# A change to a kernel

A Trainium2 kernel in Tile. Each change is traced through the code before it is run; then its result is given, and at the end why.

## The inputs

The reference program's inputs, by name, type and shape:

~~~text
L0_attn_x: float32 [8, 512, 256]
L0_attn_conv_w: float32 [256, 1, 3]
L0_attn_maa_x: float32 [256]
L0_attn_maa_w: float32 [256]
L0_attn_maa_k: float32 [256]
L0_attn_maa_v: float32 [256]
L0_attn_maa_r: float32 [256]
L0_attn_maa_g: float32 [256]
L0_attn_maa_w1: float32 [256, 160]
L0_attn_maa_w2: float32 [5, 32, 256]
L0_attn_time_decay: float32 [256]
L0_attn_decay_w1: float32 [256, 64]
L0_attn_decay_w2: float32 [64, 256]
L0_attn_Wr: float32 [256, 256]
L0_attn_Wk: float32 [256, 256]
L0_attn_Wv: float32 [256, 256]
L0_attn_Wg: float32 [256, 256]
L0_attn_Wo: float32 [256, 256]
L0_attn_ln_w: float32 [256]
L0_attn_ln_b: float32 [256]
L0_attn_gate_w: float32 [256, 256]
L0_attn_gate_b: float32 [256]
L0_ffn_Wg: float32 [8, 256]
L0_ffn_W1: float32 [8, 704, 256]
L0_ffn_W2: float32 [8, 704, 256]
L0_ffn_W3: float32 [8, 256, 704]
L1_attn_norm1_w: float32 [256]
L1_attn_norm2_w: float32 [256]
L1_attn_g_wq: float32 [256, 256]
L1_attn_g_kv_down: float32 [256, 64]
L1_attn_g_k_up: float32 [64, 64]
L1_attn_g_v_up: float32 [64, 64]
L1_attn_g_wo: float32 [256, 256]
L1_attn_l_wq: float32 [256, 256]
L1_attn_l_wk: float32 [256, 64]
L1_attn_l_wv: float32 [256, 64]
L1_attn_l_wo: float32 [256, 256]
L1_ffn_router_w: float32 [16, 256]
L1_ffn_correction_bias: float32 [16]
L1_ffn_gate_w: float32 [16, 256, 64]
L1_ffn_up_w: float32 [16, 256, 64]
L1_ffn_down_w: float32 [16, 64, 256]
L1_ffn_shared_gate_w: float32 [512, 256]
L1_ffn_shared_up_w: float32 [512, 256]
L1_ffn_shared_down_w: float32 [256, 512]
~~~

## The kernel

This version passes the check below. Parts that the changes do not touch are left out, as marked.

~~~python
from contextlib import ExitStack
import numpy as np
import concourse.bass as bass
import concourse.tile as tile
from concourse import mybir
from concourse._compat import with_exitstack
F32 = mybir.dt.float32
I32 = mybir.dt.int32
AF = mybir.ActivationFunctionType
ALU = mybir.AluOpType
AX = mybir.AxisListType
PSUM = bass.MemoryType.PSUM
DRAM = bass.MemoryType.DRAM
P = 128
B, T, D = 8, 512, 256
NC = D // P
NT = T // P
H = 16
HD = 16
PAD = 2
E0, H0 = 8, 704
NJ0 = H0 // P
CH = 256
NS = CH // P
TOP0 = 2
NCH = B * T * TOP0 // CH + E0 - 1
NSLOT = NCH * CH
NTT = B * NT
GU0 = (2 * NJ0 + 1) * NC * P
DN0 = (NJ0 + 1) * D
# ... lines 31 to 37 left out
VECS = (
    "conv0", "conv1", "conv2", "maa_x", "maa_w", "maa_k", "maa_v", "maa_r", "maa_g",
    "time_decay", "ln_w", "ln_b", "gate_b", "norm1_w", "norm2_w",
)
VEC = {n: i for i, n in enumerate(VECS)}
_C = {}
_at = 0
for _n, _w in (
    ("ident", P), ("take", 32 + 24), ("mean", P), ("center", P), ("tri8", E0 * E0),
    ("before", P), ("fresh", E0 * NTT), ("full", T * B // CH), ("chunk", NCH), ("part", 1),
    ("tri16", E1 * E1), ("tri4", G1 * G1), ("causal", P), ("band", P + WIN),
    ("cos_g", NT * HD), ("sin_g", NT * HD), ("cos_l", NT * HD), ("sin_l", NT * HD),
# ... lines 50 to 54 left out
def constants():
# ... lines 56 to 58 left out
    def put(name, a):
        lo, hi = _C[name]
        out[:, lo:hi] = np.broadcast_to(np.asarray(a, f).reshape(-1, hi - lo), (P, hi - lo))
    put("ident", p == q)
    put("take", np.arange(32 + 24)[None, :] == 24 + p // HD)
    block = (p % 8 == q % 8).astype(f) / HD
    put("mean", block)
    put("center", (p == q).astype(f) - block)
# ... lines 67 to 69 left out
    put("fresh", np.arange(E0 * NTT)[None, :] % NTT != 0)
    put("full", np.arange(T * B // CH)[None, :] * CH)
    put("chunk", np.arange(NCH)[None, :])
# ... lines 73 to 76 left out
    for s, base in (("g", 1000000.0), ("l", 10000.0)):
        inv = f(1.0) / f(base) ** (np.arange(0, HD, 2, dtype=f) / f(HD))
        ang = np.arange(T, dtype=f)[:, None] * inv[None, :]
        cos = np.repeat(np.cos(ang), 2, axis=1)
        sin = np.stack([-np.sin(ang), np.sin(ang)], axis=-1).reshape(T, HD)
        for name, a in ((f"cos_{s}", cos), (f"sin_{s}", sin)):
            put(name, a.reshape(NT, P, HD).transpose(1, 0, 2).reshape(P, NT * HD))
    pick = (np.arange(E1)[:, None] == np.arange(E1 * H1)[None, :] // H1).astype(f)
    return out, pick
def by_value():
    row = np.arange(D)
    c, g, s, hh = row // P, row % P // 32, row % 32 // 8, row % 8
    return c * P + hh * HD + 4 * s + g
def bc(ap, axis, n):
    shape = list(ap.shape)
    shape.insert(axis, n)
# ... lines 93 to 106 stand in the diff
    vec_e, act_e, pool_e, pe = nc.vector, nc.scalar, nc.gpsimd, nc.tensor
    const = ctx.enter_context(tc.tile_pool(name="const", bufs=1))
    stream = ctx.enter_context(tc.tile_pool(name="stream", bufs=1, space=DRAM))
    small = ctx.enter_context(tc.tile_pool(name="small", bufs=2))
    cst = const.tile([P, FIRST_L1], F32, name="cst")
    act_e.dma_start(cst, a["cst"][:, :FIRST_L1])
    C = {n: cst[:, lo:hi] for n, (lo, hi) in _C.items() if hi <= FIRST_L1}
    ident = C["ident"]
    vecs = const.tile([P, len(VECS), NC], F32, name="vecs")
    act_e.dma_start(vecs, a["vecs"])
    wg0 = const.tile([P, NC, E0], F32, name="wg0")
    act_e.dma_start(wg0, a["wg0"])
    def V(name, c):
        return vecs[:, VEC[name], c : c + 1]
# ... lines 121 to 123 left out
    after = [stream.tile([T, D], F32, name=f"after{b}", tag=f"after{b}") for b in range(B)]
    outs = stream.tile([NSLOT, D], F32, name="outs")
    slot = [const.tile([P, NTT], I32, name=f"slot{i}", tag=f"slot{i}") for i in range(2)]
    wslot = [const.tile([P, NTT], F32, name=f"wslot{i}", tag=f"wslot{i}") for i in range(2)]
    mhalf = const.tile([P, NT * (H + KVH)], F32, name="mhalf")
    pool_e.memset(mhalf, -0.5)
    geps = const.tile([P, 1], F32, name="geps")
    vec_e.memset(geps, 1e-05 * 8.0**2)
    def rsqrt(o, x, n):
        pool_e.tensor_tensor(o, x, mhalf[:, :n], ALU.pow)
    def layer_norm(dst, src, tag):
# ... lines 135 to 140 left out
        vec_e.tensor_scalar(rs, mv[:, :, 1], 1e-05, None, ALU.add)
# ... lines 142 to 146 left out
    def chosen(dst, s, n, k, tri, tmp, tag, tags=None):
        rows = s.shape[1]
        tags = tags or (f"gt{n}", f"eq{n}")
        gt = tmp.tile([P, rows, n, n], F32, tag=tags[0], name=f"gt{n}_{tag}", bufs=1)
        eq = tmp.tile([P, rows, n, n], F32, tag=tags[1], name=f"eq{n}_{tag}", bufs=1)
        other, own = bc(s, 2, n), bc(s, 3, n)
        vec_e.tensor_tensor(gt, other, own, ALU.is_gt)
        vec_e.tensor_tensor(eq, other, own, ALU.is_equal)
        vec_e.tensor_tensor(
            eq.rearrange("p r i j -> p r (i j)"), eq.rearrange("p r i j -> p r (i j)"),
            bc(tri, 1, rows), ALU.mult,
        )
        vec_e.tensor_tensor(gt, gt, eq, ALU.add)
        vec_e.tensor_reduce(dst, gt, AX.X, ALU.add)
        vec_e.tensor_scalar(dst, dst, float(k), None, ALU.is_lt)
    def hidden_tile(xT, w, pool, hpool, tag):
        g = pool.tile([P, T], F32, tag="gu", name=f"g_{tag}")
        for c in range(NC):
            pe.matmul(g, w[:, 0, c * P : (c + 1) * P], xT[c], start=c == 0, stop=c == NC - 1)
        u = pool.tile([P, T], F32, tag="gu", name=f"u_{tag}")
        for c in range(NC):
            pe.matmul(u, w[:, 1, c * P : (c + 1) * P], xT[c], start=c == 0, stop=c == NC - 1)
        h = hpool.tile([P, T], F32, tag="h", name=f"h_{tag}")
        act_e.activation(h, g, AF.Silu)
# ... lines 171 to 185 stand in the diff
        m1w = keep.tile([P, NC, 160], F32, name="m1w")
        act_e.dma_start(m1w, a["maa_w1"])
        m2a = keep.tile([P, D], F32, name="m2a")
        act_e.dma_start(m2a, a["maa_w2"][0:P])
        m2b = keep.tile([96, D], F32, name="m2b")
        act_e.dma_start(m2b[64:, :], a["maa_w2"][P : P + 32])
        dw1 = keep.tile([P, NC, 64], F32, name="dw1")
        act_e.dma_start(dw1, a["decay_w1"])
        dw2 = keep.tile([64, D], F32, name="dw2")
        act_e.dma_start(dw2, a["decay_w2"])
        score = keep.tile([P, NTT, E0], F32, name="score")
        pick0 = keep.tile([P, NTT, E0], F32, name="pick0")
        slots = dram.tile([NSLOT, D], F32, name="slots", bufs=1)
        lines = [dram.tile([D, T], F32, name=f"xnT{b}", tag=f"xnT{b}", bufs=1) for b in range(B)]
        xns = [ex.tile([P, NT, D], F32, name=f"xn{b}", tag=f"xn{b}", bufs=1) for b in range(B)]
        def clear_slots():
            zero = rw.tile([P, D], F32, tag="t5a", name="zero")
            vec_e.memset(zero, 0.0)
            n = NSLOT // P
# ... lines 205 to 230 stand in the diff
            yield
        wrow = keep.tile([P, NCH], I32, name="wrow")
        def place():
            def tmp(shape, name, tag=None):
                return rw.tile(shape, F32, tag=tag or name, name=name, bufs=2 if tag == "gn" else 1)
            def flat(x):
                return x.rearrange("p t e -> p (t e)")
# ... lines 238 to 244 stand in the diff
            vec_e.tensor_copy(cnt, ps[:, 1, :].rearrange("p (t e) -> p e t", e=E0))
            vec_e.tensor_tensor_scan(
                out=flat(upto), data0=C["fresh"], data1=flat(cnt), initial=0.0,
                op0=ALU.mult, op1=ALU.add,
            )
            nf = T * B // CH
            over = tmp([P, E0, nf], "over", "gn")
            vec_e.tensor_tensor(over, bc(upto[:, :, NTT - 1], 2, nf), bc(C["full"], 1, E0), ALU.is_gt)
            ch, chto = tmp([P, E0], "ch"), tmp([P, E0], "chto")
            vec_e.tensor_reduce(ch, over, AX.X, ALU.add)
            vec_e.tensor_tensor_scan(
                out=chto, data0=one[:, :E0], data1=ch, initial=0.0, op0=ALU.mult, op1=ALU.add
            )
            past = tmp([P, NCH, E0], "past", "x")
            vec_e.tensor_tensor(past, bc(C["chunk"], 2, E0), bc(chto, 1, NCH), ALU.is_ge)
            own = tmp([P, NCH], "own")
            vec_e.tensor_reduce(own, past, AX.X, ALU.add)
            vec_e.tensor_scalar(own, own, float(E0 - 1), float(P), ALU.min, ALU.mult)
            vec_e.tensor_scalar(own, own, C["part"], None, ALU.add)
            vec_e.tensor_copy(wrow, own)
            vec_e.tensor_tensor(chto, chto, ch, ALU.subtract)
            vec_e.tensor_scalar(chto, chto, float(CH), None, ALU.mult)
            vec_e.tensor_tensor(upto, upto, cnt, ALU.subtract)
            vec_e.tensor_tensor(upto, upto, bc(chto, 2, NTT), ALU.add)
            pos = tmp([P, NTT, E0], "pos", "gn")
            vec_e.tensor_tensor(
                pos, ps[:, 0, :].rearrange("p (t e) -> p t e", e=E0),
                upto.rearrange("p e t -> p t e"), ALU.add,
            )
            at, low, high = tmp([P, NTT, E0], "at", "gt8"), tmp([P, NTT], "low"), tmp([P, NTT], "high")
            vec_e.tensor_scalar(at, pos, -1.0, float(NSLOT), ALU.mult, ALU.add)
            vec_e.tensor_tensor(at, at, pick0, ALU.mult)
            vec_e.tensor_reduce(low, at, AX.X, ALU.max)
            vec_e.tensor_scalar(low, low, -1.0, float(NSLOT), ALU.mult, ALU.add)
            vec_e.tensor_copy(slot[0], low)
            vec_e.tensor_tensor(at, pos, pick0, ALU.mult)
            vec_e.tensor_reduce(high, at, AX.X, ALU.max)
            vec_e.tensor_copy(slot[1], high)
            vec_e.tensor_tensor(at, pos, bc(high, 2, E0), ALU.is_equal)
            vec_e.tensor_tensor(at, at, pick0, ALU.mult)
            vec_e.tensor_tensor(pos, pick0, at, ALU.subtract)
# ... lines 286 to 356 stand in the diff
            pool_e.memset(xnT[:, :, 0:PAD], 0.0)
            pool_e.memset(xnT[:, :, PAD + T :], 0.0)
            nc.sync.dma_start(
# ... lines 360 to 365 stand in the diff
                return rw.tile([P, NC, T], F32, tag=tag, name=f"{tag}_{b}", bufs=bufs)
            def bank(name):
                return ps_rw.tile([P, T], F32, tag="rw", name=f"{name}_{b}")
            def project(w, xs, co, name):
                ps = bank(name)
                for c in range(NC):
                    pe.matmul(
                        ps, wmix[:, w, c, co * P : (co + 1) * P], xs[c],
                        start=c == 0, stop=c == NC - 1,
                    )
                return ps
            dx = big("dx", 1)
            for c in range(NC):
                o = dx[:, c, :]
# ... lines 380 to 392 stand in the diff
                vec_e.scalar_tensor_tensor(t, dxs[c], V("maa_x", c), xT[c], ALU.mult, ALU.add)
                xxx.append(t)
# ... lines 395 to 411 stand in the diff
                    if f < 4:
                        rows = slice(32 * f, 32 * f + 32)
# ... lines 414 to 560 stand in the diff
        hpool = l1.enter_context(tc.tile_pool(name="h1", bufs=8))
        ps_gu = l1.enter_context(tc.tile_pool(name="ps_gu1", bufs=2, space=PSUM))
        ps_sc = l1.enter_context(tc.tile_pool(name="ps_sc", bufs=4, space=PSUM))
        ps_o = l1.enter_context(tc.tile_pool(name="ps_o", bufs=1, space=PSUM))
        ps_m = l1.enter_context(tc.tile_pool(name="ps_m", bufs=1, space=PSUM))
        cst1 = keep.tile([P, NCONST - FIRST_L1], F32, name="cst1")
        act_e.dma_start(cst1, a["cst"][:, FIRST_L1:])
        for n, (lo, hi) in _C.items():
            if lo >= FIRST_L1:
                C[n] = cst1[:, lo - FIRST_L1 : hi - FIRST_L1]
        gq = keep.tile([P, NC, D], F32, name="gq")
        act_e.dma_start(gq, a["g_wq"])
        gdown = keep.tile([P, NC, 64], F32, name="gdown")
# ... lines 574 to 592 left out
        pool_e.memset(kpad, 0.0)
        def bank(name):
            return ps_m.tile([P, T], F32, tag="m", name=name)
        def transposed(src, name, outs):
            for c in range(NC):
                ps = bank(f"{name}{c}")
# ... lines 599 to 602 left out
                outs(c, ps)
        def rms_scale(x, name):
            sq = at.tile([P, NT, D], F32, tag="t2", name=f"sq_{name}")
            act_e.activation(sq, x, AF.Square)
            rs = small.tile([P, NT], F32, tag="rms", name=f"rms_{name}")
            vec_e.tensor_reduce(rs, sq, AX.X, ALU.add)
            vec_e.tensor_scalar(rs, rs, 1.0 / D, 1e-06, ALU.mult, ALU.add)
            rsqrt(rs, rs, NT)
            return rs
        def attention(x, xT, rs, window, name):
            NH = H + KVH
            qk = at.tile([P, NT, NH * HD], F32, tag="qk", name=f"qk_{name}")
            va = at.tile([P, NT, KVH, 32], F32, tag="va", name=f"va_{name}")
            pool_e.memset(va[:, :, :, HD : HD + 1], 1.0)
            pool_e.memset(va[:, :, :, HD + 1 :], 0.0)
            if not window:
                latT = at.tile([64, T], F32, tag="latT", name=f"latT_{name}")
                ps = bank(f"lat_{name}")
                for c in range(NC):
                    pe.matmul(
                        ps[:64, :], gdown[:, c, :], xT[:, c, :], start=c == 0, stop=c == NC - 1
                    )
                act_e.copy(latT, ps[:64, :])
            for t in range(NT):
                ps = bank(f"qkv{t}_{name}")
                cols = slice(t * P, (t + 1) * P)
                wq = lqkv if window else gq
                n = D + P if window else D
                for c in range(NC):
                    pe.matmul(
                        ps[:, :n], xT[:, c, cols], wq[:, c, :], start=c == 0, stop=c == NC - 1
# ... lines 634 to 637 left out
                act_e.activation(qk[:, t, :], ps[:, : NH * HD], AF.Copy, scale=sc)
                act_e.activation(
                    va[:, t, :, :HD],
                    ps[:, NH * HD : D + P].rearrange("p (h d) -> p h d", d=HD), AF.Copy, scale=sc,
                )
            s = "l" if window else "g"
            cos = C[f"cos_{s}"].rearrange("p (n d) -> p n d", d=HD)
            sin = C[f"sin_{s}"].rearrange("p (n d) -> p n d", d=HD)
            qk4 = qk.rearrange("p n (h d) -> p n h d", d=HD)
            t1 = at.tile([P, NT, NH, HD], F32, tag="t1", name=f"t1_{name}")
            t2 = at.tile([P, NT, NH, HD], F32, tag="t2", name=f"t2_{name}")
            vec_e.tensor_tensor(t1, qk4, bc(cos, 2, NH), ALU.mult)
            for i in range(2):
                vec_e.tensor_tensor(
                    t2[:, :, :, i::2], qk4[:, :, :, 1 - i :: 2], bc(sin[:, :, i::2], 2, NH),
                    ALU.mult,
                )
            vec_e.tensor_tensor(t1, t1, t2, ALU.add)
            sq = at.tile([P, NT, NH, HD], F32, tag="t2", name=f"sqk_{name}")
            act_e.activation(sq, t1, AF.Square)
            rn = at.tile([P, NT, NH], F32, tag="rn", name=f"rn_{name}")
            vec_e.tensor_reduce(rn, sq, AX.X, ALU.add)
            vec_e.tensor_scalar(rn, rn, 1.0 / HD, 1e-06, ALU.mult, ALU.add)
# ... lines 661 to 663 left out
            vec_e.tensor_tensor(
                qn.rearrange("p n (h d) -> p n h d", d=HD), t1[:, :, :H, :],
                bc(rn[:, :, :H], 3, HD), ALU.mult,
            )
            for odd in range(2):
                view = kpad[:, :, odd, :].rearrange("p n (k w) -> p n k w", w=4 * HD)
                for rep in range(2):
                    at0 = rep * 2 * HD + odd * HD
                    vec_e.tensor_tensor(
                        view[:, :, :, at0 : at0 + HD], t1[:, :, H:, :], bc(rn[:, :, H:], 3, HD),
# ... lines 674 to 676 left out
            transposed(qn, f"qT_{name}", lambda c, ps: act_e.copy(qT[:, c, :], ps))
            kT = []
            for odd in range(2):
                kt = at.tile([P, NC, T], F32, tag=f"kT{odd}", name=f"kT{odd}_{name}", bufs=2)
                transposed(
                    kpad[:, :, odd, :], f"kT{odd}_{name}",
                    lambda c, ps, kt=kt: vec_e.tensor_copy(kt[:, c, :], ps),
                )
                kT.append(kt)
# ... lines 686 to 689 left out
            mask = C["band" if window else "causal"]
            for c in range(NC):
                for odd in range(2):
                    o = ps_o.tile([P, T], F32, tag="o", name=f"o{c}{odd}_{name}")
                    for kts in units:
                        tag = f"{c}{odd}{kts[0]}_{name}"
# ... lines 696 to 702 left out
                        for kt, n, a0 in zip(kts, ns, ats):
                            q0 = kt * P
                            for i in range(4):
                                rows = slice(32 * i, 32 * i + 32)
                                pe.matmul(
                                    scs[i][:, a0 : a0 + n], kT[odd][rows, c, q0 : q0 + P],
                                    qT[rows, c, q0 : q0 + n], start=a0 == 0,
                                    stop=True, skip_group_check=True,
                                )
                        for i in range(4):
                            act_e.activation(pt[:, i, :end], scs[i][:, :end], AF.Exp, scale=0.25)
                        if window:
                            for n, a0 in zip(ns, ats):
                                vec_e.tensor_tensor(
                                    pt[:, :, a0 : a0 + n], pt[:, :, a0 : a0 + n],
                                    bc(mask[:, :n], 1, 4), ALU.mult,
                                )
                        else:
                            for a0 in ats:
                                vec_e.tensor_tensor(
                                    pt[:, :, a0 : a0 + P], pt[:, :, a0 : a0 + P], bc(mask, 1, 4),
                                    ALU.mult,
                                )
                        for kt, n, a0 in zip(kts, ns, ats):
# ... lines 727 to 734 left out
                    oT = at.tile([P, T], F32, tag="latT", name=f"oT{c}{odd}_{name}")
                    act_e.copy(oT, o)
                    ps = bank(f"oq{c}{odd}_{name}")
# ... lines 738 to 740 left out
                    rec = small.tile([P, NT, 4], F32, tag="rec", name=f"rec{c}{odd}_{name}")
                    vec_e.reciprocal(rec, oq[:, :, :, HD])
                    vec_e.tensor_tensor(
                        att6[:, :, c, :, odd, :], bc(rec, 3, HD), oq[:, :, :, :HD], ALU.mult
                    )
            attT = at.tile([P, NC, T], F32, tag="qn", name=f"attT_{name}")
            transposed(att, f"attT_{name}", lambda c, ps: act_e.copy(attT[:, c, :], ps))
            wo = lo_w if window else go
            for t in range(NT):
                ps = bank(f"wo{t}_{name}")
# ... lines 751 to 755 left out
                vec_e.tensor_tensor(x[:, t, :], x[:, t, :], ps[:, :D], ALU.add)
        def route(b, xT):
            ps = bank(f"lg_{b}")
            for t in range(NT):
                for c in range(NC):
                    pe.matmul(
                        ps[:, t * E1 : (t + 1) * E1], xT[:, c, t * P : (t + 1) * P], rtw[:, c, :],
                        start=c == 0, stop=c == NC - 1,
                    )
            def rt(n, tag):
                return at.tile([P, NT, n], F32, tag=tag, name=f"{tag}_{b}")
            s, sb, sel = rt(E1, "rs"), rt(E1, "rsb"), rt(E1, "rsel")
            gsel, gs = rt(G1, "rg"), rt(G1, "rgs")
            act_e.activation(s.rearrange("p n e -> p (n e)"), ps[:, : NT * E1], AF.Sigmoid)
            vec_e.tensor_tensor(sb, s, bc(cbias, 1, NT), ALU.add)
            def groups(x):
                return x.rearrange("p n (g e) -> p (n g) e", g=G1)
            chosen(groups(sel), groups(sb), E1 // G1, 2, C["tri4"], at, f"g{b}")
# ... lines 774 to 793 left out
        def ffn(b, xT, cT, acc):
            xs = [xT[:, c, :] for c in range(NC)]
            hs = []
            for j in range(NF1):
                h = hidden_tile(xs, w1[j], ps_gu, hpool, f"1_{b}_{j}")
                if j < NR1:
                    ps = ps_gu.tile([P, T], F32, tag="gu", name=f"cb_{b}_{j}")
# ... lines 801 to 803 left out
                if j % 6 == 5:
                    lo = j - 5
                    for t in range(NT):
                        y = ps_gu.tile([P, T], F32, tag="gu", name=f"y1_{b}_{j}_{t}")[:, :D]
# ... lines 808 to 813 left out
        def after_layer0(b):
            acc = at.tile([P, NT, D], F32, tag="acc", name=f"acc{b}", bufs=2)
            nc.sync.dma_start(acc, tokens(after[b]))
            for t in range(NT):
                n = b * NT + t
                for i in range(2):
                    y = at.tile([P, D], F32, tag="y0", name=f"y0_{n}_{i}", bufs=4)
                    pool_e.indirect_dma_start(
                        out=y, out_offset=None, in_=outs,
                        in_offset=bass.IndirectOffsetOnAxis(ap=slot[i][:, n : n + 1], axis=0),
# ... lines 824 to 828 left out
        for b in range(B):
# ... lines 830 to 833 left out
            xT = at.tile([P, NC, T], F32, tag="xT", name=f"xT_{b}", bufs=2)
            xg = at.tile([P, NC, T], F32, tag="xg", name=f"xg_{b}")
            def both(c, ps, xT=xT, xg=xg):
# ... lines 837 to 853 left out
def layouts(i):
    def rows(w):
        return np.ascontiguousarray(w.reshape(NC, P, -1).transpose(1, 0, 2))
    def hidden(gate, up, down):
        n = down.shape[0] // P
        cut = [w.reshape(NC, P, n, P).transpose(2, 1, 0, 3).reshape(n, P, D) for w in (gate, up)]
        return np.stack([*cut, down.reshape(n, P, D)], axis=2)
    def experts(gate, up, down):
        def cut(w, lo, hi):
            return w[:, lo:hi].reshape(E0, hi - lo, NC, P).transpose(0, 3, 2, 1)
        parts = []
        for j in range(NJ0):
            for w in (gate, up):
                parts.append(cut(w, j * P, (j + 1) * P).reshape(E0, P, D))
        half = [cut(w, NJ0 * P, H0) for w in (gate, up)]
        parts.append(np.concatenate(half, axis=3).reshape(E0, P, D))
        d = np.zeros((E0, NJ0 + 1, P, D), np.float32)
        dT = down.transpose(0, 2, 1)
        d[:, :NJ0] = dT[:, : NJ0 * P].reshape(E0, NJ0, P, D)
        d[:, NJ0, 64:] = dT[:, NJ0 * P :]
        dn = d.transpose(0, 2, 1, 3).reshape(E0 * P, DN0)
        return np.concatenate(parts, axis=2).reshape(E0 * P, GU0), dn
# ... lines 876 to 888 left out
    gu, dn = experts(f0["W1"], f0["W2"], f0["W3"])
# ... lines 890 to 938 left out
~~~

## The check

Each version is built for the chip and then run in the instruction-level simulator with its race detector on. The run must end, and the outputs must be finite and agree with the reference within bounds. A version can fail by a data race, a semaphore race, a deadlock, NaN or inf, wrong values, a read of memory that it has not written, or a refusal by the build. The simulator fills memory that was never written with NaN and refuses most reads of bytes that still belong to an earlier tile. Tile gives a tile its slot at its first write; tiles of one tag take their slots in the order in which the code first writes them, while other ready work may be reordered; a deadlock over slots is found when the kernel is built.

## Change 1, to the kernel above

~~~diff
--- before.py
+++ after.py
@@ -93,14 +93,18 @@
     return ap.unsqueeze(axis).to_broadcast(shape)
 def tokens(x):
     return x.rearrange("(n p) d -> p n d", p=P)
-def weave(lead, n, *sides):
-    for i in range(n):
-        next(lead, None)
-        for gen, m in sides:
-            for _ in range(m * (i + 1) // n - m * i // n):
-                next(gen, None)
-    for _ in lead:
-        pass
+class Turns:
+    def __init__(self):
+        self.running = []
+    def add(self, *gens):
+        self.running += gens
+    def turn(self):
+        for gen in list(self.running):
+            if next(gen, self) is self:
+                self.running.remove(gen)
+    def finish(self):
+        while self.running:
+            self.turn()
 @with_exitstack
 def two_layers(ctx: ExitStack, tc: tile.TileContext, a: dict, out: bass.AP):
     nc = tc.nc
@@ -171,15 +175,16 @@
         vec_e.tensor_tensor(h, h, u, ALU.mult)
         return h
     with ExitStack() as l0:
+        l0.enter_context(tc.manual_schedule())
         keep = l0.enter_context(tc.tile_pool(name="keep0", bufs=1))
         rw = l0.enter_context(tc.tile_pool(name="rw", bufs=1))
         ew = l0.enter_context(tc.tile_pool(name="ew", bufs=2))
-        hpool = l0.enter_context(tc.tile_pool(name="h0", bufs=5))
+        hpool = l0.enter_context(tc.tile_pool(name="h0", bufs=4))
         ex = l0.enter_context(tc.tile_pool(name="ex", bufs=2))
         dram = l0.enter_context(tc.tile_pool(name="dram", bufs=2, space=DRAM))
-        ps_gu = l0.enter_context(tc.tile_pool(name="ps_gu", bufs=3, space=PSUM))
-        ps_y = l0.enter_context(tc.tile_pool(name="ps_y", bufs=2, space=PSUM))
+        ps_gu = l0.enter_context(tc.tile_pool(name="ps_gu", bufs=4, space=PSUM))
         ps_rw = l0.enter_context(tc.tile_pool(name="ps_rw", bufs=2, space=PSUM))
+        ps_e = l0.enter_context(tc.tile_pool(name="ps_e", bufs=1, space=PSUM))
         ps_s = l0.enter_context(tc.tile_pool(name="ps_s", bufs=1, space=PSUM))
         wmix = keep.tile([P, 6, NC, D], F32, name="wmix")
         act_e.dma_start(wmix, a["wmix"])
@@ -205,26 +210,28 @@
             nc.sync.dma_start(slots.rearrange("(p n) d -> p n d", p=P), bc(zero, 1, n))
         def norm_and_route(b):
             xn = xns[b]
-            nc.sync.dma_start(xn, tokens(a["x"][b]))
             layer_norm(xn, xn, f"a{b}")
-            t = rw.tile([P, NC, T], F32, tag="z", name=f"xT_{b}")
-            xT = [t[:, c, :] for c in range(NC)]
+            yield
+            xT = []
             for c in range(NC):
-                ps = ps_rw.tile([P, T], F32, tag="rw", name=f"xt_{b}_{c}")
+                ps = ps_gu.tile([P, T], F32, tag="gu", name=f"xt_{b}_{c}")
                 for t in range(NT):
                     pe.transpose(
                         ps[:, t * P : (t + 1) * P], xn[:, t, c * P : (c + 1) * P], ident
                     )
-                act_e.copy(xT[c], ps)
-                nc.sync.dma_start(lines[b][c * P : (c + 1) * P], xT[c])
-            yield
-            ps = ps_y.tile([P, T], F32, tag="y", name=f"sc_{b}")
+                t = rw.tile([P, T], F32, tag="kv", name=f"xT_{b}_{c}", bufs=3)
+                act_e.copy(t, ps)
+                nc.sync.dma_start(lines[b][c * P : (c + 1) * P], t)
+                xT.append(t)
+            yield
+            ps = ps_rw.tile([P, T], F32, tag="rw", name=f"sc_{b}")
             for t in range(NT):
                 for c in range(NC):
                     pe.matmul(
                         ps[:, t * E0 : (t + 1) * E0], xT[c][:, t * P : (t + 1) * P], wg0[:, c, :],
                         start=c == 0, stop=c == NC - 1,
                     )
+            yield
             s = score[:, b * NT : (b + 1) * NT, :]
             vec_e.tensor_copy(s.rearrange("p n e -> p (n e)"), ps[:, : NT * E0])
             chosen(pick0[:, b * NT : (b + 1) * NT, :], s, E0, TOP0, C["tri8"], rw, f"a{b}")
@@ -238,7 +245,7 @@
             n = NTT * E0
             one = tmp([P, P], "one", "gn")
             vec_e.memset(one, 1.0)
-            ps = ps_y.tile([P, 2, n], F32, tag="y", name="ranks")
+            ps = ps_gu.tile([P, 2, n], F32, tag="gu", name="ranks")
             pe.matmul(ps[:, 0, :], C["before"], flat(pick0), start=True, stop=True)
             pe.matmul(ps[:, 1, :], one, flat(pick0), start=True, stop=True)
             cnt, upto = tmp([P, E0, NTT], "cnt", "gt8"), tmp([P, E0, NTT], "upto", "eq8")
@@ -286,71 +293,97 @@
             for w, of in zip(wslot, (pos, at)):
                 vec_e.tensor_tensor(of, of, score, ALU.mult)
                 vec_e.tensor_reduce(w, of, AX.X, ALU.add)
-        def scatter(b):
-            for t in range(NT):
+        def scatter():
+            for n in range(NTT):
                 for i in range(2):
-                    at = slot[i][:, b * NT + t : b * NT + t + 1]
                     pool_e.indirect_dma_start(
-                        out=slots, out_offset=bass.IndirectOffsetOnAxis(ap=at, axis=0),
-                        in_=xns[b][:, t, :], in_offset=None,
-                    )
-        def expert_chunk(i):
-            w = ew.tile([P, GU0], F32, tag="wgu", name=f"wgu_{i}", bufs=2)
-            wd = ew.tile([P, DN0], F32, tag="wdn", name=f"wdn_{i}", bufs=1)
-            for to, of in ((w, a["w0_gu"]), (wd, a["w0_dn"])):
-                pool_e.indirect_dma_start(
-                    out=to, out_offset=None, in_=of,
-                    in_offset=bass.IndirectOffsetOnAxis(ap=wrow[:, i : i + 1], axis=0),
-                )
-            yield
-            rows = slice(i * CH, (i + 1) * CH)
-            xs = ex.tile([P, NS, D], F32, tag="xs", name=f"xs_{i}", bufs=3)
-            nc.sync.dma_start(xs, slots[rows].rearrange("(n p) d -> p n d", p=P))
-            ps = ps_y.tile([P, NC, CH], F32, tag="y", name=f"xsT_{i}")
+                        out=slots,
+                        out_offset=bass.IndirectOffsetOnAxis(ap=slot[i][:, n : n + 1], axis=0),
+                        in_=xns[n // NT][:, n % NT, :], in_offset=None,
+                    )
+                yield
+        def weights(i, name, of, n, bufs):
+            w = ew.tile([P, n], F32, tag=name, name=f"{name}_{i}", bufs=bufs)
+            pool_e.indirect_dma_start(
+                out=w, out_offset=None, in_=of,
+                in_offset=bass.IndirectOffsetOnAxis(ap=wrow[:, i : i + 1], axis=0),
+            )
+            return w
+        def load_slots(i):
+            xs = ex.tile([P, NS, D], F32, tag="xs", name=f"xs_{i}", bufs=2)
+            nc.sync.dma_start(
+                xs, slots[i * CH : (i + 1) * CH].rearrange("(n p) d -> p n d", p=P)
+            )
+            return xs
+        def turned(i, xs):
+            ps = ps_gu.tile([P, NC, CH], F32, tag="gu", name=f"xsT_{i}")
             for c in range(NC):
                 for n in range(NS):
                     pe.transpose(
                         ps[:, c, n * P : (n + 1) * P], xs[:, n, c * P : (c + 1) * P], ident
                     )
-            xT = ex.tile([P, NC, CH], F32, tag="xT", name=f"xsT_{i}")
-            act_e.copy(xT, ps)
-            def hidden(o, at):
-                for c in range(NC):
-                    pe.matmul(
-                        o, w[:, at + c * P : at + (c + 1) * P], xT[:, c, :],
-                        start=c == 0, stop=c == NC - 1,
-                    )
-            hs = []
-            for j in range(0, NJ0 + 1, 2):
-                g = ps_gu.tile([P, 2, CH], F32, tag="gu", name=f"g_{i}_{j}")
-                u = ps_gu.tile([P, 2, CH], F32, tag="gu", name=f"u_{i}_{j}")
-                h = hpool.tile([P, 2, CH], F32, tag="h", name=f"h_{i}_{j}")
-                whole = min(2, NJ0 - j)
-                for k in range(whole):
-                    hidden(g[:, k, :], 2 * (j + k) * D)
-                if whole == 1:
-                    hidden(g[:, 1, :], 2 * NJ0 * D)
-                for k in range(whole):
-                    hidden(u[:, k, :], (2 * (j + k) + 1) * D)
-                act_e.activation(h[:, :whole, :], g[:, :whole, :], AF.Silu)
-                vec_e.tensor_tensor(h[:, :whole, :], h[:, :whole, :], u[:, :whole, :], ALU.mult)
-                if whole == 1:
-                    act_e.activation(h[64:, 1, :], g[:64, 1, :], AF.Silu)
-                    vec_e.tensor_tensor(h[64:, 1, :], h[64:, 1, :], g[64:, 1, :], ALU.mult)
-                hs += [h[:, 0, :], h[:, 1, :]]
-                yield
-            y = ps_y.tile([P, NS, D], F32, tag="y", name=f"y_{i}")
-            for n in range(NS):
-                for j in range(NJ0 + 1):
-                    lo = 64 * (j == NJ0)
-                    pe.matmul(
-                        y[:, n, :], hs[j][lo:, n * P : (n + 1) * P],
-                        wd[lo:, j * D : (j + 1) * D], start=j == 0, stop=j == NJ0,
-                    )
-            ys = ex.tile([P, NS, D], F32, tag="xs", name=f"ys_{i}", bufs=3)
-            act_e.copy(ys, y)
-            nc.sync.dma_start(outs[rows].rearrange("(n p) d -> p n d", p=P), ys)
-            yield
+            return ps
+        def experts():
+            nxt = weights(0, "wgu", a["w0_gu"], GU0, 2)
+            ps = turned(0, load_slots(0))
+            yield
+            for i in range(NCH):
+                w, xps = nxt, ps
+                wd = weights(i, "wdn", a["w0_dn"], DN0, 1)
+                xT = ex.tile([P, NC, CH], F32, tag="xT", name=f"xsT_{i}", bufs=1)
+                act_e.copy(xT, xps)
+                if i + 1 < NCH:
+                    nxt = weights(i + 1, "wgu", a["w0_gu"], GU0, 2)
+                    xs = load_slots(i + 1)
+                yield
+                def hidden(o, at):
+                    for c in range(NC):
+                        pe.matmul(
+                            o, w[:, at + c * P : at + (c + 1) * P], xT[:, c, :],
+                            start=c == 0, stop=c == NC - 1,
+                        )
+                hs = [hpool.tile([P, 2, CH], F32, tag="h", name=f"h_{i}_{j}") for j in range(3)]
+                def product(j, g, u):
+                    n = 2 - j // 2
+                    vec_e.tensor_tensor(hs[j][:, :n, :], hs[j][:, :n, :], u[:, :n, :], ALU.mult)
+                    if n == 1:
+                        o = hs[j][64:, 1, :]
+                        vec_e.tensor_tensor(o, o, g[64:, 1, :], ALU.mult)
+                last = None
+                for j in range(3):
+                    g = ps_gu.tile([P, 2, CH], F32, tag="gu", name=f"g_{i}_{j}")
+                    hidden(g[:, 0, :], 4 * j * D)
+                    hidden(g[:, 1, :], (4 * j + 2) * D)
+                    if last:
+                        product(j - 1, *last)
+                    yield
+                    u = ps_gu.tile([P, 2, CH], F32, tag="gu", name=f"u_{i}_{j}")
+                    n = 2 - j // 2
+                    for k in range(n):
+                        hidden(u[:, k, :], (4 * j + 2 * k + 1) * D)
+                    act_e.activation(hs[j][:, :n, :], g[:, :n, :], AF.Silu)
+                    if n == 1:
+                        act_e.activation(hs[j][64:, 1, :], g[:64, 1, :], AF.Silu)
+                    last = g, u
+                    yield
+                product(2, *last)
+                if i + 1 < NCH:
+                    ps = turned(i + 1, xs)
+                yield
+                y = ps_gu.tile([P, NS, D], F32, tag="gu", name=f"y_{i}")
+                for n in range(NS):
+                    for j in range(NJ0 + 1):
+                        lo = 64 * (j == NJ0)
+                        pe.matmul(
+                            y[:, n, :], hs[j // 2][lo:, j % 2, n * P : (n + 1) * P],
+                            wd[lo:, j * D : (j + 1) * D], start=j == 0, stop=j == NJ0,
+                        )
+                    yield
+                ys = ex.tile([P, NS, D], F32, tag="ys", name=f"ys_{i}", bufs=1)
+                act_e.copy(ys, y)
+                nc.sync.dma_start(
+                    outs[i * CH : (i + 1) * CH].rearrange("(n p) d -> p n d", p=P), ys
+                )
         made = {}
         def projections(b):
             xnT = rw.tile([P, NC, T + 2 * PAD], F32, tag="xnT", name=f"xnT_{b}")
@@ -360,6 +393,8 @@
                 xnT[:, :, PAD : PAD + T], lines[b].rearrange("(c p) t -> p c t", p=P)
             )
             xT = [xnT[:, c, PAD : PAD + T] for c in range(NC)]
+            for _ in range(3):
+                yield
             def shifted(c, s):
                 return xnT[:, c, PAD + s : PAD + s + T]
             def big(tag, bufs=2):
@@ -380,13 +415,13 @@
                 vec_e.tensor_scalar(o, xT[c], V("conv1", c), None, ALU.mult)
                 vec_e.scalar_tensor_tensor(o, shifted(c, -1), V("conv0", c), o, ALU.mult, ALU.add)
                 vec_e.scalar_tensor_tensor(o, shifted(c, 1), V("conv2", c), o, ALU.mult, ALU.add)
+                yield
             dxs = [dx[:, c, :] for c in range(NC)]
-            yield
             sig = big("sig")
+            pss = [project(5, dxs, co, f"gate{co}") for co in range(NC)]
+            yield
             for co in range(NC):
-                ps = project(5, dxs, co, f"gate{co}")
-                act_e.activation(sig[:, co, :], ps, AF.Sigmoid, bias=V("gate_b", co))
-            yield
+                act_e.activation(sig[:, co, :], pss[co], AF.Sigmoid, bias=V("gate_b", co))
             xxx = []
             for c in range(NC):
                 t = rw.tile([P, T], F32, tag="xf", name=f"xxx{c}_{b}", bufs=4)
@@ -395,17 +430,23 @@
             t5a = rw.tile([P, T], F32, tag="t5a", name=f"t5a_{b}")
             th = rw.tile([96, T], F32, tag="th", name=f"th_{b}")
             t5b = th[64:, :]
-            for t5, lo, r0, r1 in ((t5a, 0, 0, P), (t5b, P, 64, 96)):
+            yield
+            both = ((t5a, 0, 0, P), (t5b, P, 64, 96))
+            pss = []
+            for _, lo, r0, r1 in both:
                 ps = bank(f"t5{lo}")
                 for c in range(NC):
                     pe.matmul(
                         ps[r0:r1, :], m1w[:, c, lo : lo + r1 - r0], xxx[c],
                         start=c == 0, stop=c == NC - 1,
                     )
+                pss.append(ps)
+            yield
+            for (t5, _, r0, r1), ps in zip(both, pss):
                 act_e.activation(t5, ps[r0:r1, :], AF.Tanh)
             yield
             def mixed(f, name):
-                xs = []
+                pss, xs = [], []
                 for c in range(NC):
                     ps = bank(f"m{f}{c}")
                     cols = slice(c * P, (c + 1) * P)
@@ -414,147 +455,189 @@
                         pe.matmul(ps, m2a[rows, cols], t5a[rows, :], start=True, stop=True)
                     else:
                         pe.matmul(ps, m2b[64:, cols], t5b, start=True, stop=True)
+                    pss.append(ps)
+                yield
+                for c in range(NC):
                     t = rw.tile([P, T], F32, tag="xf", name=f"xf{f}{c}_{b}", bufs=4)
-                    vec_e.scalar_tensor_tensor(t, ps, V(name, c), dxs[c], ALU.add, ALU.mult)
+                    vec_e.scalar_tensor_tensor(t, pss[c], V(name, c), dxs[c], ALU.add, ALU.mult)
                     pool_e.tensor_tensor(t, t, xT[c], ALU.add)
                     xs.append(t)
+                yield
+                yield
                 return xs
-            v = big("v")
-            xs = mixed(2, "maa_v")
-            yield
+            def projected(f, w, name, tag):
+                xs = yield from mixed(f, f"maa_{name}")
+                pss = [project(w, xs, co, f"{name}{co}") for co in range(NC)]
+                yield
+                return big(tag), pss
+            v, pss = yield from projected(2, 2, "v", "v")
             for co in range(NC):
-                act_e.copy(v[:, co, :], project(2, xs, co, f"v{co}"))
+                act_e.copy(v[:, co, :], pss[co])
             vd = dram.tile([D, T], F32, tag="vd", name=f"vd_{b}")
             nc.sync.dma_start(vd.rearrange("(c p) t -> p c t", p=P), v)
             yield
-            k = big("k")
-            xs = mixed(1, "maa_k")
-            yield
+            k, pss = yield from projected(1, 1, "k", "k")
             for co in range(NC):
-                act_e.mul(k[:, co, :], project(1, xs, co, f"k{co}"), -1.0)
+                act_e.mul(k[:, co, :], pss[co], -1.0)
             yield
             d = rw.tile([P, NC, T + 1], F32, tag="d", name=f"d_{b}", bufs=2)
             pool_e.memset(d[:, :, T:], 0.0)
             dT = d[:, :, :T]
-            xs = mixed(0, "maa_w")
-            yield
+            xs = yield from mixed(0, "maa_w")
             ps = bank("dw")
             for c in range(NC):
                 pe.matmul(ps[:64, :], dw1[:, c, :], xs[c], start=c == 0, stop=c == NC - 1)
+            yield
             act_e.activation(th[:64, :], ps[:64, :], AF.Tanh)
+            yield
+            pss = []
             for co in range(NC):
-                ps = bank(f"w{co}")
-                pe.matmul(ps, dw2[:, co * P : (co + 1) * P], th[:64, :], start=True, stop=True)
-                act_e.activation(dT[:, co, :], ps, AF.Exp, bias=V("time_decay", co))
+                pss.append(bank(f"w{co}"))
+                pe.matmul(
+                    pss[co], dw2[:, co * P : (co + 1) * P], th[:64, :], start=True, stop=True
+                )
+            yield
+            for co in range(NC):
+                act_e.activation(dT[:, co, :], pss[co], AF.Exp, bias=V("time_decay", co))
             act_e.activation(dT, dT, AF.Exp, scale=-1.0)
             yield
             q = rw.tile([P, NC, T + 1], F32, tag="v", name=f"q_{b}", bufs=2)
             vec_e.tensor_scalar(q, d, 1.0, -1e-12, ALU.subtract, ALU.min)
             vec_e.scalar_tensor_tensor(q, d, 1.0, q, ALU.add, ALU.mult)
+            yield
             dq = big("dq")
             for c in range(NC):
                 vec_e.reciprocal(dq[:, c, :], q[:, c, :T])
                 yield
             vec_e.tensor_tensor(dq, dq, q[:, :, 1:], ALU.mult)
             vec_e.tensor_tensor(dq, dq, dT, ALU.mult)
+            yield
             vec_e.tensor_tensor(k, k, q[:, :, 1:], ALU.mult)
             yield
-            r = big("r")
-            xs = mixed(3, "maa_r")
-            yield
+            r, pss = yield from projected(3, 0, "r", "r")
             for co in range(NC):
-                act_e.copy(r[:, co, :], project(0, xs, co, f"r{co}"))
-            yield
-            g = big("g")
-            xs = mixed(4, "maa_g")
-            yield
+                act_e.copy(r[:, co, :], pss[co])
+            yield
+            g, pss = yield from projected(4, 3, "g", "g")
             for co in range(NC):
-                act_e.activation(g[:, co, :], project(3, xs, co, f"g{co}"), AF.Silu)
+                act_e.activation(g[:, co, :], pss[co], AF.Silu)
             made[b] = vd, sig, k, d, dq, r, g
-            yield
-        def scans(b):
-            vd, sig, k, d, dq, r, g = made.pop(b)
-            def bank(name):
-                return ps_rw.tile([P, T], F32, tag="rw", name=f"{name}_{b}")
-            x = rw.tile([P, NT, D], F32, tag="x", name=f"x_{b}")
-            nc.sync.dma_start(x, tokens(a["x"][b]))
-            NV = 2
-            z = rw.tile([P, NC, T], F32, tag="z", name=f"z_{b}")
-            for c in range(NC):
-                y = ps_s.tile([P, T], F32, tag="ys", name=f"ys{c}_{b}")
+        NV = 2
+        STEPS = P // (P // HD) // NV
+        def spread(b, c, vg):
+            kv = rw.tile([P, NV, T], F32, tag="kv", name=f"kv{c}{vg}_{b}", bufs=3)
+            for hh in range(P // HD):
+                row = c * P + hh * HD + vg * NV
+                nc.sync.dma_start(
+                    kv[hh * HD : (hh + 1) * HD], bc(made[b][0][row : row + NV, :], 0, HD)
+                )
+            return kv
+        def scans(turns):
+            todo = [(b, c, vg) for b in range(B) for c in range(NC) for vg in range(STEPS)]
+            kvs = {todo[0]: spread(*todo[0])}
+            sums = None
+            for n, (b, c, vg) in enumerate(todo):
+                if c == vg == 0:
+                    x = rw.tile([P, NT, D], F32, tag="x", name=f"x_{b}")
+                    z = rw.tile([P, NC, T], F32, tag="z", name=f"z_{b}")
+                    if b + 1 < B:
+                        turns.add(projections(b + 1))
+                _, _, k, d, dq, r, _ = made[b]
                 dc, qc, kc, rc = d[:, c, 1:], dq[:, c, :], k[:, c, :], r[:, c, :]
-                for vg in range(HD // NV):
-                    kv = rw.tile([P, NV, T], F32, tag="kv", name=f"kv{c}{vg}_{b}", bufs=3)
-                    for hh in range(P // HD):
-                        row = c * P + hh * HD + vg * NV
-                        nc.sync.dma_start(
-                            kv[hh * HD : (hh + 1) * HD],
-                            bc(vd[row : row + NV, :], 0, HD),
-                        )
-                    vec_e.tensor_tensor(kv, kv, bc(kc, 1, NV), ALU.mult)
-                    for i in range(NV):
-                        vec_e.tensor_tensor_scan(
-                            out=kv[:, i, :], data0=qc, data1=kv[:, i, :], initial=0.0,
-                            op0=ALU.mult, op1=ALU.add,
-                        )
-                        vec_e.tensor_tensor_scan(
-                            out=kv[:, i, ::-1], data0=dc[:, ::-1], data1=kv[:, i, ::-1],
-                            initial=0.0, op0=ALU.mult, op1=ALU.add,
-                        )
-                    vec_e.tensor_tensor(kv, kv, bc(rc, 1, NV), ALU.mult)
+                kv = kvs.pop((b, c, vg))
+                vec_e.tensor_tensor(kv, kv, bc(kc, 1, NV), ALU.mult)
+                if sums:
+                    sums()
+                if vg == 0:
+                    y = ps_s.tile([P, T], F32, tag="ys", name=f"ys{c}_{b}")
+                if n + 1 < len(todo) and (todo[n + 1][0] in made):
+                    kvs[todo[n + 1]] = spread(*todo[n + 1])
+                yield
+                for i in range(NV):
+                    vec_e.tensor_tensor_scan(
+                        out=kv[:, i, :], data0=qc, data1=kv[:, i, :], initial=0.0,
+                        op0=ALU.mult, op1=ALU.add,
+                    )
+                    vec_e.tensor_tensor_scan(
+                        out=kv[:, i, ::-1], data0=dc[:, ::-1], data1=kv[:, i, ::-1],
+                        initial=0.0, op0=ALU.mult, op1=ALU.add,
+                    )
+                    yield
+                vec_e.tensor_tensor(kv, kv, bc(rc, 1, NV), ALU.mult)
+                def sums(b=b, c=c, vg=vg, kv=kv, y=y, z=z, x=x):
                     for i in range(NV):
                         r0, at = (vg * NV + i) % 4 * 32, (vg * NV + i) // 4
                         pe.matmul(
                             y[r0 : r0 + 32, :], C["take"][:, 24 - 8 * at : 56 - 8 * at],
                             kv[:, i, :], start=at == 0, stop=at == 3, skip_group_check=True,
                         )
-                    yield
-                yg = rw.tile([P, T], F32, tag="gn", name=f"yg{c}_{b}", bufs=2)
-                vec_e.tensor_tensor(yg, sig[:, c, :], y, ALU.mult)
-                yc = bank(f"yc{c}")
-                pe.matmul(yc, C["center"], yg, start=True, stop=True)
-                sq = rw.tile([P, T], F32, tag="gn", name=f"sq{c}_{b}", bufs=2)
-                act_e.activation(sq, yc, AF.Square)
-                var = bank(f"var{c}")
-                pe.matmul(var, C["mean"], sq, start=True, stop=True)
-                sd = rw.tile([P, T], F32, tag="gn", name=f"sd{c}_{b}", bufs=2)
-                act_e.activation(sd, var, AF.Sqrt, bias=geps)
-                vec_e.reciprocal(sd, sd)
-                zc = z[:, c, :]
-                vec_e.tensor_tensor(zc, sd, yc, ALU.mult)
-                vec_e.tensor_scalar(zc, zc, V("ln_w", c), V("ln_b", c), ALU.mult, ALU.add)
-                pool_e.tensor_tensor(zc, zc, g[:, c, :], ALU.mult)
-            for t in range(NT):
-                ps = bank(f"o{t}")
-                for c in range(NC):
-                    pe.matmul(
-                        ps[:, :D], z[:, c, t * P : (t + 1) * P], wmix[:, 4, c, :],
-                        start=c == 0, stop=c == NC - 1,
-                    )
-                vec_e.tensor_tensor(x[:, t, :], x[:, t, :], ps[:, :D], ALU.add)
+                    if vg == STEPS - 1:
+                        turns.add(ending(b, c, y, z, x))
+                yield
+            sums()
+        def ending(b, c, y, z, x):
+            _, sig, _, _, _, _, g = made[b]
+            if c == 0:
+                nc.sync.dma_start(x, tokens(a["x"][b]))
+            yg = rw.tile([P, T], F32, tag="gn", name=f"yg{c}_{b}", bufs=2)
+            vec_e.tensor_tensor(yg, sig[:, c, :], y, ALU.mult)
+            yield
+            yc = ps_e.tile([P, T], F32, tag="e", name=f"yc{c}_{b}")
+            pe.matmul(yc, C["center"], yg, start=True, stop=True)
+            yield
+            sq = rw.tile([P, T], F32, tag="gn", name=f"sq{c}_{b}", bufs=2)
+            act_e.activation(sq, yc, AF.Square)
+            yield
+            var = ps_rw.tile([P, T], F32, tag="rw", name=f"var{c}_{b}")
+            pe.matmul(var, C["mean"], sq, start=True, stop=True)
+            yield
+            sd = rw.tile([P, T], F32, tag="gn", name=f"sd{c}_{b}", bufs=2)
+            act_e.activation(sd, var, AF.Sqrt, bias=geps)
+            yield
+            vec_e.reciprocal(sd, sd)
+            yield
+            zc = z[:, c, :]
+            vec_e.tensor_tensor(zc, sd, yc, ALU.mult)
+            vec_e.tensor_scalar(zc, zc, V("ln_w", c), V("ln_b", c), ALU.mult, ALU.add)
+            pool_e.tensor_tensor(zc, zc, g[:, c, :], ALU.mult)
+            yield
+            if c + 1 < NC:
+                return
+            made.pop(b)
+            yield
+            for t in range(0, NT, 2):
+                ps = ps_e.tile([P, 2, D], F32, tag="e", name=f"o{t}_{b}")
+                for i in range(2):
+                    for k in range(NC):
+                        pe.matmul(
+                            ps[:, i, :], z[:, k, (t + i) * P : (t + i + 1) * P], wmix[:, 4, k, :],
+                            start=k == 0, stop=k == NC - 1,
+                        )
+                yield
+                vec_e.tensor_tensor(x[:, t : t + 2, :], x[:, t : t + 2, :], ps, ALU.add)
             nc.sync.dma_start(tokens(after[b]), x)
-            yield
-        def experts():
-            for i in range(NCH):
-                yield from expert_chunk(i)
-        def fronts():
-            for b in range(B):
-                yield from norm_and_route(b)
-        NPRO, NSCAN = 16, 2 * HD // 2
+        def idle(n):
+            for _ in range(n):
+                yield
+        def then(*gens):
+            for gen in gens:
+                yield from gen
         clear_slots()
-        front = fronts()
-        for _ in range(2):
-            next(front)
-        weave(front, 2 * B - 2, (projections(0), NPRO))
+        for b in range(B):
+            nc.sync.dma_start(xns[b], tokens(a["x"][b]))
+        turns = Turns()
+        for b in range(B):
+            turns.add(norm_and_route(b))
+            turns.turn()
+            if b == 3:
+                turns.add(projections(0))
+            turns.turn()
         place()
-        for b in range(B):
-            scatter(b)
-        ffn0 = experts()
-        for b in range(B):
-            sides = [(ffn0, 5 * NCH // (B - 1) + 1)]
-            if b + 1 < B:
-                sides.append((projections(b + 1), NPRO))
-            weave(scans(b), NSCAN, *sides)
+        turns.finish()
+        turns.add(then(scatter(), experts()))
+        for _ in scans(turns):
+            turns.turn()
+        turns.finish()
     with ExitStack() as l1:
         keep = l1.enter_context(tc.tile_pool(name="keep1", bufs=1))
         at = l1.enter_context(tc.tile_pool(name="at", bufs=1))
~~~

### Trace

1. The hunks, in order.
- `weave` is replaced by `Turns`: `add` appends generators, `turn` advances each by one segment, `finish` drains them.
- Layer 0 enters `tc.manual_schedule()`. Pool `h0` goes from 5 to 4 buffers. PSUM becomes `ps_gu` 4, `ps_rw` 2, `ps_e` 1, `ps_s` 1.
- `norm_and_route`: the load moves out; `xT` becomes two tiles of tag "kv"; transposes use tag "gu"; scores use tag "rw"; yields are added after the layer norm and after the score matmuls.
- `place`: "ranks" moves to tag "gu".
- `scatter`, `weights`, `load_slots`, `turned`, `experts` replace the old scatter and `expert_chunk`; tags wgu, wdn, xs, xT, ys, h, gu.
- `projections`: matmul segments and evacuation segments are split by yields.
- `spread`, `scans`, `ending` replace the old scan; tags kv, ys, gn, e, rw, x, z.
- The driver: loads of all `xns`, a loop of turns, `place()`, `finish`, then scatter and experts beside scans.

2. PSUM space. 4 + 2 + 1 + 1 = 8 tiles of one bank each. The Trainium skill's PSUM page gives 8 banks of 2 KiB per partition. `[P, 2, CH]` in fp32 is 2·256·4 = 2048 bytes, one bank; `[P, 2, n]` with n = 32·8 = 256 is also 2048. The space fits exactly.

3. Expert slots. Are there enough of tag "gu" and "h"? In one chunk `xps` is released by `act_e.copy(xT, xps)`, then g0, u0, g1 are held; product 0 releases u0 before u1 is written, and silu 0 has already released g0. At most 4 are live. Tag "h": three tiles per chunk, four slots; h_{i+1}_1 needs h_i_0, whose last reader is the y matmul of chunk i, traced earlier. `wdn` with one buffer is rewritten after those same y matmuls. These close.

4. Partial h tile. For j = 2, n = 1: `hs[2][:, :1]` is written by silu, and `hs[2][64:, 1, :]` by the second silu. The y matmul at j = 5 uses `lo = 64`, so it reads rows 64 to 127 only. `g[:, 1, :]` for j = 2 comes from offset 10·D = 2·NJ0·D, the half block. Rows and columns agree with what was written.

5. Scan tiles. One step of `scans` has four yields, a batch has 16 steps, 64 turns. `kv`: in step n, `sums()` reads kv of n−1 before `spread` makes kv of n+1, so three slots suffice. `ys`: the new y is first written one step (4 turns) after `ending` reads the old y in its first segment. `projections(b+1)` sets `made` in its segment 40, before turn 64, and `made.pop(b)` comes after the last `spread` of b. No missing key.

6. Slots of "rw" across generators. `projections` takes both banks in segments 5, 7, 9, 12 and so on and releases them one segment later. In the scan phase `ending(b, 0)` begins at turn 32, writes `var` at turn 35 and reads it at 36; `projections(b+1)`, earlier in the list, takes two banks in segment 36. The second bank's first write is thus traced before the `Sqrt` that releases `var`. Does this hang? If order is kept per engine, ACT's `Sqrt` depends only on an earlier PE matmul, so PE merely waits. If slots must be free in whole trace order, it would block. The printed code does not settle which of these `manual_schedule` does. The same pattern occurs in the opening phase at turn 12 (gate banks, then `sc_5`). It stays a possible deadlock.

7. The opening loop. `norm_and_route` has segments: s0 layer norm, yield; s1 transposes into xT, yield; s2 score matmuls into `ps`, yield; s3 `tensor_copy` into `score` and `chosen(pick0[:, b * NT : (b + 1) * NT, :], ...)`. So s3 is the fourth advance. The loop does `turns.add(norm_and_route(b))` and two `turns.turn()` per b.
- b = 0: turns 0 and 1 run s0 and s1; turns 2 and 3, in iteration b = 1, run s2 and s3.
- b = 3: s0, s1 at turns 6, 7; s2, s3 at 8, 9.
- b = 6: s0, s1 at 12, 13; s2, s3 at 14, 15.
- b = 7: s0, s1 at 14, 15. The loop ends there. s2 and s3 would be turns 16 and 17.

8. What follows the loop? `place()` comes next, and only then `turns.finish()`. Is `place` perhaps a generator whose body runs later? Its printed body is plain statements, and it is called without iteration, so it traces at once. Does it read batch 7? `pe.matmul(ps[:, 0, :], C["before"], flat(pick0), ...)` and `pe.matmul(ps[:, 1, :], one, flat(pick0), ...)` take all 32·8 = 256 columns. Columns 28·8 = 224 to 255 are batch 7.

9. Who writes those columns under that name before the read? `pick0` and `score` come from `keep` with one buffer each and no memset is printed for them. Their only visible writer is s3, sliced by b. In the old code `weave(front, 2 * B - 2, ...)` ended with `for _ in lead: pass`, which exhausted every front before `place()`; that went with the removed block. Could tracking make the read wait for the later write? A dependency follows trace order: the matmul is traced first, so the turn-17 write becomes a write after read. The read of columns 224 to 255 has no producer on any schedule.

10. Effect downstream. The counts, `upto` at `NTT - 1`, `ch` and `wrow` all take in those columns, as do `slot` and `wslot`; `score` for tiles 28 to 31 is multiplied in unwritten too. Unwritten bytes are NaN in the simulator, so ranks and the indirect DMA indices would be spoiled as well if that read were let through.

11. Weighing. The read of unwritten `pick0` columns is certain. The slot clash of step 6 is possible and depends on the builder; if strict, it would be met at build. NaN would arise as a consequence of the unwritten read rather than from arithmetic. The forecast is a failure by a read of memory never written, with a slot deadlock or a NaN report as the alternatives.

Verdict before the run: it reads memory that it has not written, or goes out of bounds (chance of passing: 4 in 100).

### Result

The version read memory that it had not written, or went out of bounds.

~~~text
RuntimeError: Attempt to read data for sbuf tensor pick0_131 (id: 22) accessed memory that's partially uninitialized
~~~

## Trying a fix

Steps 7 to 9 found this. The message's `pick0_131` is the `pick0` tile, 131 and id 22 being labels; "partially" fits batch 7's missing columns. Two more turns before `place()` supply them and those of `score`, and leave the rest of `projections(0)` to `turns.finish()`.

~~~diff
--- before.py
+++ after.py
@@ -633,4 +633,6 @@
                 turns.add(projections(0))
             turns.turn()
+        for _ in range(2):
+            turns.turn()
         place()
         turns.finish()
~~~

Turns 16 and 17 run the score matmuls and `chosen` of batch 7, so all 256 columns are written before "ranks". The order among the generators stays as it was; only `place()` moves two turns later, and no pool grows. The failing version evidently got past its build, including the "rw" clash of step 6. What remains is a race or wrong value later in scatter, experts or scans, hidden until now by the early stop. Chance of passing: 86 in 100.

The patched version passed the check.

The run confirms that two more turns before `place()` suffice; the patched version was not run on a chip. The patch cures the fault: the last batch's picks are now traced before the ranking. It gives up only tracing `place()` ahead of two segments of `projections(0)`. Moving `turns.finish()` before `place()` would also mend it, untested, but would trace all the rest of `projections(0)` first.

## Why change 1 failed

The check fails most reads of tile bytes that the version has not written, this matmul's read of `pick0` among them. Dependencies follow trace order, so a write traced after a read cannot supply it. Before the change the count of advances protected these lines: a front had two segments, and the two `next(front)` calls and the 14 advances in `weave` made 16, two for each of the 8 batches. The change splits a front into four segments and gives the last one only two turns before `place()`.

A chip would meet the fault too (not run): leftover bytes would enter the ranks, the expert choice in `wrow` and the row indices of the indirect DMAs.

The trace in hindsight. The forecast was right, and steps 7 to 9 decided it. Step 9 names the drain `for _ in lead: pass` as what finished the fronts in the old code; by the 16 advances before it, every batch's picks were already traced, and the drain only ended the generator. Step 6 was left open on how `manual_schedule` treats slots of tag "rw". The turn order it describes, at turn 12 and at scan turns 35 and 36, is also in the patched version, which builds and ends, so it is no deadlock there. The same order of banks comes back at turn 16, where `mixed` takes both before `sc_7`, and that too passed. Step 9's "no memset is printed" rested partly on left-out lines; the message bears it out.

To carry over. When a change alters where generators yield or how often they are advanced before a shared read, count each generator's advances up to the segment that writes the shared tile, the last one's above all, and compare with where that read is traced.
